# A change to a kernel

A Trainium2 kernel in raw Bass. Each change is traced through the code before it is run; then its result is given, and at the end why.

## The inputs

From the reference program:

~~~python
kernel_name = 'mk_seq_postln_d4_jaxref_r8_1d4ce8'
~~~

The reference program's inputs, by name, type and shape:

~~~text
L0_attn_x: float32 [8, 256, 256]
L0_attn_norm_scale: float32 [256]
L0_attn_in_proj_w: float32 [256, 1284]
L0_attn_conv_weight: float32 [4, 512]
L0_attn_conv_bias: float32 [512]
L0_attn_A_log: float32 [4]
L0_attn_dt_bias: float32 [4]
L0_attn_D: float32 [512]
L0_attn_out_proj_w: float32 [512, 256]
L0_ffn_w_gate: int8 [256, 1024]
L0_ffn_w_up: int8 [256, 1024]
L0_ffn_w_down: int8 [1024, 256]
L0_ffn_s_gate: float32 [1024]
L0_ffn_s_up: float32 [1024]
L0_ffn_s_down: float32 [256]
L1_attn_w_qkv: float32 [256, 6144]
L1_attn_w_o: float32 [2048, 256]
L1_ffn_gate_w: float32 [32, 256]
L1_ffn_Wg: float32 [32, 256, 96]
L1_ffn_Wu: float32 [32, 256, 96]
L1_ffn_Wd: float32 [32, 96, 256]
L1_ffn_cWg: float32 [16, 256, 128]
L1_ffn_cWu: float32 [16, 256, 128]
L1_ffn_cWd: float32 [16, 128, 256]
L2_attn_in_proj_w: float32 [1024, 256]
L2_attn_conv_w: float32 [512, 4]
L2_attn_conv_b: float32 [512]
L2_attn_x_proj_w: float32 [160, 512]
L2_attn_dt_proj_w: float32 [512, 128]
L2_attn_dt_proj_b: float32 [512]
L2_attn_A_log: float32 [512, 16]
L2_attn_D: float32 [512]
L2_attn_out_proj_w: float32 [256, 512]
L2_ffn_w_gate_up: float32 [2048, 256]
L2_ffn_w_proj: float32 [256, 1024]
L3_attn_ln1_g: float32 [256]
L3_attn_ln1_b: float32 [256]
L3_attn_ln2_g: float32 [256]
L3_attn_ln2_b: float32 [256]
L3_attn_wq: float32 [256, 256]
L3_attn_bq: float32 [256]
L3_attn_wkv: float32 [256, 32]
L3_attn_bkv: float32 [32]
L3_attn_wo: float32 [256, 256]
L3_attn_bo: float32 [256]
L3_attn_wfc: float32 [256, 1024]
L3_attn_bfc: float32 [1024]
L3_attn_wproj: float32 [1024, 256]
L3_attn_bproj: float32 [256]
L3_ffn_W_router: float32 [256, 8]
L3_ffn_W_gate: float32 [256, 688]
L3_ffn_W_up: float32 [256, 688]
L3_ffn_W_down: float32 [688, 256]
L3_ffn_sA_gate: float32 [256, 8]
L3_ffn_sB_gate: float32 [8, 688]
L3_ffn_sA_up: float32 [256, 8]
L3_ffn_sB_up: float32 [8, 688]
L3_ffn_sA_down: float32 [688, 8]
L3_ffn_sB_down: float32 [8, 256]
L3_ffn_A_gate: float32 [8, 256, 8]
L3_ffn_B_gate: float32 [8, 8, 688]
L3_ffn_A_up: float32 [8, 256, 8]
L3_ffn_B_up: float32 [8, 8, 688]
L3_ffn_A_down: float32 [8, 688, 8]
L3_ffn_B_down: float32 [8, 8, 256]
L3_ffn_expert_bias: float32 [8]
~~~

## The kernel

This version passes the check below. Parts that the changes do not touch are left out, as marked.

~~~python
from contextlib import ExitStack
import concourse.bass as bass
from concourse import mybir
P = 128
F32 = mybir.dt.float32
F32R = mybir.dt.float32r
BF16 = mybir.dt.bfloat16
I32 = mybir.dt.int32
I8 = mybir.dt.int8
ALU = mybir.AluOpType
ACT = mybir.ActivationFunctionType
AX_X = mybir.AxisListType.X
ITEMS, SEQ, D = 8, 256, 256
NT = SEQ // P
KC = D // P
# ... lines 16 to 18 left out
POOL_DMA_SEMS = range(180, 186)
class Phase:
    def __init__(self, nc, ctx, name, shared):
        self.nc, self.ctx, self.name = nc, ctx, name
        self.X, self.ident, self.half, self.eps = shared.X, shared.ident, shared.half, shared.eps
# ... lines 24 to 27 left out
        self.carrier = self.sb("carrier", [P, 1])
        self.mv = self.sb("mv", [P, NT, 2])
        self.vpe = self.sb("vpe", [P, NT])
        self.rstd = self.sb("rstd", [P, NT])
# ... lines 32 to 37 left out
    def semaphores(self, names):
        return [self.ctx.enter_context(self.nc.semaphore(f"{self.name}_{n}", num=self.free_sems.pop(0))) for n in names.split()]
    def sb(self, n, shape, dt=F32):
        return self.ctx.enter_context(self.nc.sbuf_tensor(f"{self.name}_{n}", shape, dt))
    def ps(self, n):
        return self.ctx.enter_context(self.nc.psum_tensor(f"{self.name}_{n}", [P, 512], F32))
# ... lines 44 to 57 left out
def stage(ph, pool, i):
    pool.wait_ge(ph.x_turned, i)
    ph.nc.gpsimd.tensor_copy(ph.xin[:, :, :], ph.X[:, i]).then_inc(ph.x_staged, 1)
def turn(ph, pe, i, bank=None):
# ... lines 62 to 72 left out
def keep_high(ph, act, i, high, bank=None):
# ... lines 74 to 76 left out
def keep_low(ph, dve, i, high, low, ready, bank=None):
# ... lines 78 to 81 left out
def add_and_stats(ph, dve, i, y, times=None):
# ... lines 83 to 85 left out
        ph.nc.vector.scalar_tensor_tensor(out=ph.r[:, :, :], in0=ph.X[:, i], scalar=times, in1=y,
                                          op0=ALU.mult, op1=ALU.add).then_inc(ph.y_added, 1)
    dve.wait_ge(ph.y_added, i + 1)
    mean_and_variance(ph, dve, i)
def mean_and_variance(ph, dve, i):
    for j in range(NT):
        ph.nc.vector.bn_stats(ph.stats[:, j, :], ph.r[:, j, :]).then_inc(ph.stats_ready, 1)
    dve.wait_ge(ph.stats_ready, (i + 1) * NT)
    ph.nc.vector.memset(ph.carrier[:, :], 0.0)
    for j in range(NT):
        ph.nc.vector.bn_aggr(ph.mv[:, j, :], ph.stats[:, j, :]).then_inc(ph.var_ready, 1)
def rstd(ph, pool, i):
    pool.wait_ge(ph.var_ready, (i + 1) * NT)
    ph.nc.gpsimd.tensor_tensor(ph.vpe[:, :], ph.mv[:, :, 1], ph.eps[:, :], ALU.add).then_inc(ph.eps_added, 1)
    pool.wait_ge(ph.eps_added, i + 1)
    ph.nc.gpsimd.tensor_tensor(ph.rstd[:, :], ph.vpe[:, :], ph.half[:, :], ALU.pow).then_inc(ph.rstd_ready, 1)
def normalize(ph, dve, i):
    dve.wait_ge(ph.rstd_ready, i + 1)
    for j in range(NT):
        ph.nc.vector.tensor_scalar(ph.X[:, i, j], ph.r[:, j, :], ph.mv[:, j, 0:1], ph.rstd[:, j:j + 1],
                                   ALU.subtract, ALU.mult).then_inc(ph.x_done, 1)
def l0_attn(nc, sh, w):
    DI = w["L0_attn_out_proj_w"].shape[0]
# ... lines 109 to 118 left out
    with ExitStack() as ctx:
        ph = Phase(nc, ctx, "l0a", sh)
# ... lines 121 to 163 left out
        yg = ph.sb("yg", [P, NT, DI])
# ... lines 165 to 170 left out
        def _(sp):
# ... lines 172 to 176 left out
                sp.dma_start(Alog[:, j, :], row(w["L0_attn_A_log"])).then_inc(small_loaded, 16)
# ... lines 178 to 183 stand in the diff
        @block.gpsimd
# ... lines 185 to 518 left out
def l0_ffn(nc, sh, w):
    FF = w["L0_ffn_s_gate"].shape[1] * P
    FC = FF // P
    with ExitStack() as ctx:
        ph = Phase(nc, ctx, "l0f", sh)
# ... lines 524 to 538 left out
        NB = 4
        GU = [ph.ps(f"GU{n}") for n in range(NB)]
# ... lines 541 to 552 left out
            def item(i, p, first=False):
                stage(ph, pool, i + 1)
                if not first:
                    rstd(ph, pool, i - 1)
# ... lines 557 to 574 left out
            def item(i, p, first=False):
                pe.wait_ge(ph.xT_ready, i + 1)
                pe.wait_ge(xl_ready, i + 1)
                for f in range(FC):
                    if not first or f >= NB:
                        pe.wait_ge(gu_used, i * FC + f - NB + 1)
                    for half, wt in enumerate((wg, wu)):
                        for kc in range(KC):
                            for x in (xh[p], xl[p]):
                                last = nc.tensor.matmul(GU[f % NB][:, half * SEQ:(half + 1) * SEQ],
                                                        wt[:, kc, f * P:(f + 1) * P], x[:, kc, :],
                                                        start=(kc == 0 and x is xh[p]), stop=(kc == KC - 1 and x is xl[p]))
                    last.then_inc(gu_ready, 1)
                    if f == 1:
                        turn(ph, pe, i + 1)
                    if f == 2 and not first:
                        down(i - 1, 1 - p)
# ... lines 592 to 601 left out
            def item(i, p, first=False):
                for step in range(FC + 1):
                    if step < FC:
                        f = step
                        act.wait_ge(gu_ready, i * FC + f + 1)
                        if not first or f >= 2:
                            act.wait_ge(gu_used, i * FC + f - 1)
                        nc.scalar.activation(gs[:, f % 2, :], GU[f % NB][:, 0:SEQ], ACT.Silu, scale=sg[:, f:f + 1]
                                             ).then_inc(silu_ready, 1)
                    if step >= 1:
                        f = step - 1
                        act.wait_ge(gu_used, i * FC + f + 1)
                        if f == 0:
                            act.wait_ge(ph.y_ready, i - 1 if not first else 0)
                        nc.scalar.copy(ah[p][:, f, :], a[:, f % 2, :]).then_inc(ah_ready, 1)
                    if step == 2:
                        keep_high(ph, act, i + 1, xh[1 - p])
# ... lines 619 to 665 left out
def product(pe, out, parts, first=True, last=True, **more):
# ... lines 667 to 670 left out
def l1_attn(nc, sh, w):
# ... lines 672 to 674 left out
    with ExitStack() as ctx:
        ph = Phase(nc, ctx, "l1a", sh)
# ... lines 677 to 684 left out
        SLOTS = 3
        w_loaded = ph.semaphores(" ".join(f"w_loaded{n}" for n in range(SLOTS)))
# ... lines 687 to 705 left out
        S = [ph.ps(f"S{n}") for n in range(2)]
# ... lines 707 to 744 left out
            def item(i, p, steps, first=False):
                stage(ph, pool, i + 1)
                if not first:
                    rstd(ph, pool, i - 1)
# ... lines 749 to 932 left out
def l1_ffn(nc, sh, w):
    E, _, EI = w["L1_ffn_Wg"].shape
    SE, _, SI = w["L1_ffn_cWg"].shape
    TOPK = 4
    WIDE = E + 8 - TOPK
    SMALL_SCALE = 0.05
    SATURATED = 17.328680
# ... lines 940 to 960 stand in the diff
        dL = ph.sb("dL", [EI, E, D])
        dS = ph.sb("dS", [SI, SE, D])
        tri = ph.sb("tri", [P, P])
        ones = ph.sb("ones", [P, P])
# ... lines 965 to 971 stand in the diff
        left = ph.sb("left", [P, NT, WIDE])
        sel = ph.sb("sel", [P, TT, E])
        run = ph.sb("run", [P, TT + 1, E])
# ... lines 975 to 982 stand in the diff
        su = ph.sb("su", [P, TT])
        rs = ph.sb("rs", [P, TT])
        n_e = ph.sb("n_e", [P, E])
        over = ph.sb("over", [P, E, TT])
# ... lines 987 to 996 left out
        rowp = ph.sb("rowp", [1, P * 4], I32)
        xl = [ph.sb(f"xl{n}", [P, D]) for n in range(XL)]
        xt = [ph.sb(f"xt{n}", [P, KC, P]) for n in range(2)]
        s = [ph.sb(f"s{n}", [P, EI + SI]) for n in range(2)]
# ... lines 1001 to 1011 stand in the diff
        AT = [ph.ps(f"AT{n}") for n in range(2)]
        YP = [ph.ps(f"YP{n}") for n in range(2)]
        LG, RK = GU, AT
        steps = Steps(dve_steps, 0)
        block = ctx.enter_context(nc.Block())
# ... lines 1017 to 1025 stand in the diff
                    for kc in range(KC):
# ... lines 1027 to 1035 left out
            sp.wait_ge(rows_out, 16 * TT * TOPK)
# ... lines 1037 to 1046 left out
            for n in range(YO):
                sp.wait_ge(rows_back[n], 16 * len(range(n, TILES, YO)))
        @block.gpsimd
        def _(pool):
            nc.gpsimd.memset(ones[:, :], 1.0).then_inc(fill_ready, 1)
            nc.gpsimd.memset(lc[:, :, :, E:WIDE], BIG).then_inc(fill_ready, 1)
            for n in range(2):
                nc.gpsimd.memset(a[n][:, :, :], 0.0).then_inc(fill_ready, 1)
            nc.gpsimd.memset(run[:, 0, :], 0.0).then_inc(fill_ready, 1)
            nc.gpsimd.iota(base[:, :], [[ROOM, E]], base=1, channel_multiplier=0,
                           allow_small_or_imprecise_dtypes=True).then_inc(fill_ready, 1)
            nc.gpsimd.iota(thr[:, :], [[P, TT]], base=0, channel_multiplier=0,
# ... lines 1059 to 1071 stand in the diff
                    for k in range(TOPK):
                        nc.gpsimd.indirect_dma_start(
# ... lines 1074 to 1094 stand in the diff
                if i >= 2:
                    pe.wait_ge(kept, i - 1)
                for kc in range(KC):
                    for j in range(NT):
                        last = nc.tensor.transpose(XT[i % 2][:, kc * SEQ + j * P:kc * SEQ + (j + 1) * P],
                                                   sh.X[:, i, j, kc * P:(kc + 1) * P], sh.ident[:, :])
# ... lines 1101 to 1128 left out
            nc.tensor.matmul(YP[0][:, 0:E], ones[:, :], run[:, TT, :], start=True, stop=True).then_inc(count_ready, 1)
            def turn_tile(t):
                pe.wait_ge(x_in[t % XL], 16 * (t // XL + 1))
                if t >= 2:
                    pe.wait_ge(xt_kept, t - 1)
                else:
                    pe.wait_ge(kept, ITEMS)
                for kc in range(KC):
# ... lines 1137 to 1145 stand in the diff
                else:
                    pe.wait_ge(logits_kept, ITEMS * 2)
                for kc in range(KC):
                    nc.tensor.matmul(GU[t % 2][:, 0:2 * EI], xt[t % 2][:, kc, :], wL[:, kc, bass.ds(large, 1), :],
                                     start=(kc == 0), stop=(kc == KC - 1))
                for kc in range(KC):
                    last = nc.tensor.matmul(GU[t % 2][:, 2 * EI:2 * (EI + SI)], xt[t % 2][:, kc, :], wS[:, kc, bass.ds(small, 1), :],
                                            start=(kc == 0), stop=(kc == KC - 1))
                last.then_inc(gu_ready, 1)
            def turn_a(t):
                pe.wait_ge(a_ready, t + 1)
                if t >= 2:
                    pe.wait_ge(aT_kept, t - 1)
                else:
                    pe.wait_ge(idx_ready, ITEMS)
                for n in range(2):
# ... lines 1162 to 1169 stand in the diff
                else:
                    pe.wait_ge(tab_ready, 1)
                nc.tensor.matmul(YP[t % 2][:, 0:D], aT[t % 2][0:EI, 0, :], dL[:, bass.ds(large, 1), :], start=True, stop=False)
                nc.tensor.matmul(YP[t % 2][:, 0:D], aT[t % 2][:, 1, :], dS[:, bass.ds(small, 1), :],
                                 start=False, stop=True).then_inc(down_ready, 1)
            pe.wait_ge(tab_loaded, 32)
# ... lines 1176 to 1186 stand in the diff
                    down(t - 2)
        @block.scalar
        def _(act):
            for i in range(ITEMS):
                act.wait_ge(turned, i + 1)
                if i >= 2:
                    act.wait_ge(logits_ready, i - 1)
# ... lines 1194 to 1214 stand in the diff
                    nc.scalar.copy(yo[q % YO][:, :], YP[q % 2][:, 0:D]).then_inc(y_kept, 1)
# ... lines 1216 to 1222 stand in the diff
                dve.wait_ge(logits_ready, i + 1)
# ... lines 1224 to 1290 left out
            first, room, shift, rank = (last_e[:, n, :] for n in range(4))
# ... lines 1292 to 1306 left out
            for t in range(TILES + 2):
                if t < TILES:
                    dve.wait_ge(silu_ready, t + 1)
                    if t >= 2:
                        dve.wait_ge(a_turned, t - 1)
                    nc.vector.tensor_tensor(a[t % 2][:, 0, 0:EI], s[t % 2][:, 0:EI], GU[t % 2][:, EI:2 * EI], ALU.mult)
                    nc.vector.scalar_tensor_tensor(out=a[t % 2][:, 1, :], in0=s[t % 2][:, EI:EI + SI], scalar=SMALL_SCALE,
                                                   in1=GU[t % 2][:, 2 * EI + SI:2 * (EI + SI)], op0=ALU.mult, op1=ALU.mult
                                                   ).then_inc(a_ready, 1)
                if 1 <= t <= TILES:
                    q = t - 1
                    dve.wait_ge(a_turned, q + 1)
# ... lines 1319 to 1338 stand in the diff
    NS = w["L2_attn_A_log"].shape[1]
    R = w["L2_attn_dt_proj_w"].shape[0]
    UN = 4
# ... lines 1342 to 1351 stand in the diff
         lo_kept, bc_kept, b_turned, b_kept, c_stored, cb_ready, diag_ready, abs_ready, relu_ready, e_ready, w1_ready,
         corr_ready, base_ready, ln_ready, log_ready, delta_ready, dx_ready, dx_turned, dxT_kept, dA_ready, dB_ready,
         scanned, hc_ready, sum_ready, xD_ready, yg_ready, yg_turned, ygT_kept, id64_ready, tap_ready, half_dB) = ph.semaphores(
            "w_loaded small_loaded a_exp a_ready cleared xp_ready conv_step xs_ready z_ready z_kept low_ready lo_kept "
            "bc_kept b_turned b_kept c_stored cb_ready diag_ready abs_ready relu_ready e_ready w1_ready corr_ready "
# ... lines 1357 to 1362 stand in the diff
        wo = ph.sb("wo", [P, FC, D])
# ... lines 1364 to 1371 left out
        delta = [ph.sb(f"delta{n}", [P, FC, SEQ]) for n in range(2)]
# ... lines 1373 to 1377 left out
        bc = ph.sb("bc", [P, SEQ])
        Bt = ph.sb("Bt", [P, NT, NS])
# ... lines 1380 to 1388 stand in the diff
        dB = [ctx.enter_context(nc.psum_tensor(f"l2a_dB{n}", [P, UN * SEQ], F32)) for n in range(2)]
        YS = [ph.ps(f"YS{n}") for n in range(NT)]
        pair_of = lambda t, h: t[:, h * 2:h * 2 + 2, :].rearrange("p a b -> p (a b)")
        flat = lambda t: t[:, :, :].rearrange("p a b -> p (a b)")
        block = ctx.enter_context(nc.Block())
        @block.sync
        def _(sp):
# ... lines 1396 to 1399 left out
            sp.dma_start(wi[:, :, :], w["L2_attn_in_proj_w"].rearrange("(k p) n -> p k n", p=P)).then_inc(w_loaded, 16)
# ... lines 1401 to 1403 left out
            def spread(k, q):
# ... lines 1405 to 1407 left out
                sp.wait_ge(hc_ready, max(k - 1, 0) * NU)
                sp.dma_start(flat(Cb[q]), row(c_dram[q])).then_inc(cb_ready, 16)
# ... lines 1410 to 1412 left out
        def pool_diag(pool, k, q, j):
            pool.wait_ge(b_kept, k + 1)
            if not (isinstance(k, int) and k < 2):
                pool.wait_ge(dB_ready, (k - 1) * NU)
            nc.gpsimd.tensor_tensor(diag[q][:, j], id64[:, None, :].to_broadcast([P, NS, HP]),
                                    Bt[:, j, :, None].to_broadcast([P, NS, HP]), ALU.mult).then_inc(diag_ready, 1)
# ... lines 1419 to 1434 stand in the diff
                    s0 = u % HU * UN
                    h = hb[u % RING]
                    if u == 0:
                        pool.wait_ge(cb_ready, 16 * (i + 1))
# ... lines 1439 to 1445 stand in the diff
                        pool_diag(pool, i + 1, 1 - p, 0)
                    if u == 10 and ahead:
# ... lines 1448 to 1460 stand in the diff
            pe.wait_ge(dxT_kept, k * NT - 1 + pair if not isinstance(k, int) else max(k * NT - 1 + pair, 0))
# ... lines 1462 to 1498 left out
        def pe_dB(pe, i, u, q, first=False):
# ... lines 1500 to 1516 left out
        def pe_sum(pe, i, u, q, first=False):
# ... lines 1518 to 1546 left out
        def _(pe):
# ... lines 1548 to 1566 left out
            def item(i, p, first=False, ahead=2):
                k, q = i + 1, 1 - p
                for u in range(NU):
# ... lines 1570 to 1604 left out
                    if u == 13 and ahead:
# ... lines 1606 to 1618 stand in the diff
                pe_turn_back(pe, ITEMS - 1, j)
# ... lines 1620 to 1668 left out
        def act_keep_yg(act, k, j):
            act.wait_ge(ph.y_ready, k)
            act.wait_ge(yg_turned, k * NT + j + 1)
            nc.scalar.copy(ygT[:, :, j * P:(j + 1) * P], F[0][:, :].rearrange("p (c t) -> p c t", c=FC)).then_inc(ygT_kept, 1)
        def act_keep_x(act, k, q):
            act.wait_ge(ph.x_turned, k + 1)
            nc.scalar.copy(ph.xT[q][:, :, :].rearrange("p k t -> p (k t)"), F[1][:, :]).then_inc(ph.xT_ready, 1)
# ... lines 1676 to 1679 left out
        @block.scalar
# ... lines 1681 to 1694 stand in the diff
            act_ln(act, 0)
# ... lines 1696 to 1698 left out
            act.wait_ge(a_ready, 1)
            def exps(i, u, q, first=False):
# ... lines 1701 to 1710 stand in the diff
                exps(0, u, 0, first=True)
            act_tap(act, 1, 0)
            def item(i, p, first=False, ahead=2):
                k, q = i + 1, 1 - p
                for u in range(NU):
                    if u + LEAD < NU:
# ... lines 1717 to 1737 left out
                    if u == 14 and ahead:
# ... lines 1739 to 1751 stand in the diff
            base = k * TAPS + pair * (TAPS // 2)
            n = 0
            for back in range(1, CONV):
                tap = CONV - 1 - back
                for c in (pair * 2, pair * 2 + 1):
                    if back == 1:
# ... lines 1758 to 1764 left out
        def dve_plus(dve, k, q):
# ... lines 1766 to 1769 left out
            for h in range(2):
                dve.wait_ge(w1_ready, k * 2 + h + 1)
                nc.vector.scalar_tensor_tensor(out=F[h][:, :], in0=pair_of(t2, h), scalar=1.0, in1=F[h][:, :],
                                               op0=ALU.subtract, op1=ALU.subtract).then_inc(corr_ready, 1)
# ... lines 1774 to 1777 left out
        def dve_delta(dve, k, q):
# ... lines 1779 to 1782 left out
            for h in range(2):
# ... lines 1784 to 1797 stand in the diff
                dve.wait_ge(sum_ready, (k + 1) * NU)
                dve.wait_ge(yg_turned, k * NT)
                for j in range(NT):
                    nc.vector.tensor_tensor(yg[:, j, :], YS[j][:, :], sz[q][:, j, :], ALU.mult).then_inc(yg_ready, 1)
# ... lines 1802 to 1804 left out
            def item(i, p, first=False, ahead=2):
                for u in range(NU):
                    dve.wait_ge(dA_ready, i * NU + u + 1)
# ... lines 1808 to 1814 stand in the diff
                    if u == 2 and not first:
                        gate(i - 1, 1 - p)
                    if u == 7 and not first:
                        residual(i - 1)
                    if u == 10 and ahead:
                        dve_plus(dve, i + 1, 1 - p)
                    if u == 11 and not first:
# ... lines 1822 to 1836 stand in the diff
def l2_ffn(nc, sh, w):
    GROUP = 64
    FF = w["L2_ffn_w_proj"].shape[1]
# ... lines 1840 to 1843 left out
    with ExitStack() as ctx:
        ph = Phase(nc, ctx, "l2f", sh)
        (w_loaded, ones_ready, wb_ready, abs_ready, sum_ready, scale_ready, sign_ready, above_ready, signed_ready,
         hat_ready, diff_ready, q_ready, w_turned, w_kept, gu_ready, silu_ready, gu_used, sq_ready, ss_ready, ms_ready,
         inv_ready, xl_ready, ah_ready, al_ready, sq_added) = ph.semaphores(
# ... lines 1849 to 1870 left out
        NB = 4
        GU = [ph.ps(f"GU{n}") for n in range(NB)]
# ... lines 1873 to 1949 left out
            def item(i, p, first=False):
                pe.wait_ge(ph.xT_ready, i + 1)
                pe.wait_ge(xl_ready, i + 1)
                for f in range(FC):
                    if not first or f >= NB:
                        pe.wait_ge(gu_used, i * FC + f - NB + 1)
                    for half in range(2):
                        for kc in range(KC):
                            for x in (xh[p], xl[p]):
                                last = nc.tensor.matmul(GU[f % NB][:, half * SEQ:(half + 1) * SEQ],
                                                        wgu[:, kc, half * FF + f * P:half * FF + (f + 1) * P], x[:, kc, :],
                                                        start=(kc == 0 and x is xh[p]), stop=(kc == KC - 1 and x is xl[p]))
                    last.then_inc(gu_ready, 1)
                    if f == 4:
                        turn(ph, pe, i + 1)
                    if f == 2 and not first:
                        squares(i - 1, 1 - p)
                    if f in (3, 4) and not first:
                        down(i - 1, 1 - p, f - 3)
# ... lines 1969 to 1991 left out
            def item(i, p, first=False):
                for step in range(FC + 1):
                    if step < FC:
                        f = step
                        act.wait_ge(gu_ready, i * FC + f + 1)
                        if not first or f >= 2:
                            act.wait_ge(gu_used, i * FC + f - 1)
                        nc.scalar.activation(gs[:, f % 2, :], GU[f % NB][:, 0:SEQ], ACT.Silu).then_inc(silu_ready, 1)
                    if step >= 1:
                        f = step - 1
                        act.wait_ge(gu_used, i * FC + f + 1)
                        if f == 0 and not first:
                            act.wait_ge(ph.y_ready, i - 1)
                        nc.scalar.copy(ah[p][:, f, :], a[:, f, :]).then_inc(ah_ready, 1)
                    if step == 5:
                        keep_high(ph, act, i + 1, xh[1 - p])
# ... lines 2008 to 2076 left out
def l3_attn(nc, sh, w):
# ... lines 2078 to 2086 left out
    with ExitStack() as ctx:
        ph = Phase(nc, ctx, "l3a", sh)
# ... lines 2089 to 2134 left out
        S = [ph.ps(f"S{n}") for n in range(3)]
# ... lines 2136 to 2140 left out
        def _(sp):
            small = [(g1[:, :], w["L3_attn_ln1_g"]), (b1[:, :], w["L3_attn_ln1_b"]), (g2[:, :], w["L3_attn_ln2_g"]),
# ... lines 2143 to 2188 left out
            def item(i, first=False):
                if not first:
                    second_norm(i - 1)
                rsqrt(pool, var1_ready, eps1_added, rstd1_ready, mv1, vp1, rs1, i + 1)
                pool.wait_ge(r1_ready, i * NT)
                nc.gpsimd.tensor_tensor(wait_carrier[:, :], ph.half[:, 0:1], ph.half[:, 0:1], ALU.add)
                for j in range(NT):
                    nc.gpsimd.tensor_tensor(xb[:, j, :], ph.X[:, i, j], bo[:, :], ALU.add).then_inc(xb_ready, 1)
                keys(pool, i + 1)
                if not first:
                    rstd(ph, pool, i - 1)
# ... lines 2200 to 2479 left out
def l3_ffn(nc, sh, w):
    _, E, R = w["L3_ffn_A_gate"].shape
# ... lines 2482 to 2486 left out
    TOPK = 2
# ... lines 2488 to 2490 left out
    with ExitStack() as ctx:
        ph = Phase(nc, ctx, "l3f", sh)
# ... lines 2493 to 2520 left out
        GU = [ph.ps(f"GU{n}") for n in range(3)]
        LX = ph.ps("LX")
        XT = ph.ps("XT")
# ... lines 2524 to 2704 left out
def program(nc, w, out, phases=None):
    with ExitStack() as ctx:
        sh = Shared()
        sh.X = ctx.enter_context(nc.sbuf_tensor("X", [P, ITEMS + 1, NT, D], F32))
        sh.ident = ctx.enter_context(nc.sbuf_tensor("ident", [P, P], F32))
        sh.half = ctx.enter_context(nc.sbuf_tensor("minus_half", [P, NT], F32))
        sh.eps = ctx.enter_context(nc.sbuf_tensor("eps", [P, NT], F32))
        x_loaded = ctx.enter_context(nc.semaphore("x_loaded"))
# ... lines 2713 to 2718 stand in the diff
            @block.sync
            def _(sp):
                for b in range(ITEMS):
                    sp.dma_start(sh.X[:, b], x_dram[:, b]).then_inc(x_loaded, 16)
                sp.wait_ge(x_loaded, 16 * ITEMS)
            @block.gpsimd
            def _(pool):
                nc.gpsimd.memset(sh.half[:, :], -0.5).then_inc(consts_ready, 1)
                nc.gpsimd.memset(sh.eps[:, :], EPS).then_inc(consts_ready, 1)
                nc.gpsimd.memset(sh.X[:, ITEMS], 0.0).then_inc(consts_ready, 1)
                nc.gpsimd.memset(sh.ident[:, :], 0.0).then_inc(ident_cleared, 1)
# ... lines 2730 to 2765 left out
~~~

## The check

Each version is built for the chip and then run in the instruction-level simulator with its race detector on. The run must end, and the outputs must be finite and agree with the reference within bounds. A version can fail by a data race, a semaphore race, a deadlock, NaN or inf, wrong values, a read of memory that it has not written, or a refusal by the build. The simulator fills memory that was never written with NaN and refuses most reads of bytes that still belong to an earlier tile.

## Change 1, to the kernel above

~~~diff
--- before.py
+++ after.py
@@ -178,6 +178,10 @@
             sp.dma_start(Db[:, :], row(w["L0_attn_D"])).then_inc(small_loaded, 16)
             sp.dma_start(wi[:, :, :], w["L0_attn_in_proj_w"].rearrange("(k p) n -> p k n", p=P)).then_inc(w_loaded, 16)
             sp.dma_start(wo[:, :, :], w["L0_attn_out_proj_w"].rearrange("(k p) n -> p k n", p=P)).then_inc(w_loaded, 16)
+            experts = sh.moe_rows.shape[0] // (ITEMS * SEQ)
+            sp.wait_ge(w_loaded, 32)
+            sp.dma_start(sh.moe_rows.rearrange("(e r) d -> r e d", e=experts)[0:P],
+                         sh.X[:, ITEMS, 0:1, :].to_broadcast([P, experts, D])).then_inc(sh.rows_cleared, 16)
         def inverse_rms(pool, i):
             pool.wait_ge(ms_ready, i + 1)
             nc.gpsimd.tensor_tensor(inv[:, :], ms[:, :], ph.half[:, :], ALU.pow).then_inc(inv_ready, 1)
@@ -940,21 +944,21 @@
     VANISHED = 104.0
     TT = ITEMS * NT
     ROOM = TT * P
-    TILES = (TT * P * TOPK - E) // P + E
-    XL, YO, YG = 6, 4, 4
+    TILES = sh.moe_y.shape[0] // P
+    assert TILES == (TT * P * TOPK - E) // P + E
+    XL, YO = 6, 4
     with ExitStack() as ctx:
         ph = Phase(nc, ctx, "l1f", sh)
         (router_loaded, gate_up_loaded, down_loaded, fill_ready, consts_ready, turned, kept, logits_ready, logits_kept,
          sel_ready, rank_ready, idx_ready, count_ready, tab_ready, tab_stored, tab_loaded, xt_turned, xt_kept,
-         gu_ready, silu_ready, a_ready, a_turned, aT_kept, down_ready, y_kept, summed, sub_ready,
-         ex_ready, cleared, back_ready, dve_steps) = ph.semaphores(
+         gu_ready, silu_ready, a_ready, a_turned, aT_kept, down_ready, y_kept, sub_ready,
+         ex_ready, back_ready, dve_steps) = ph.semaphores(
             "router_loaded gate_up_loaded down_loaded fill_ready consts_ready turned kept logits_ready logits_kept sel_ready "
             "rank_ready idx_ready count_ready tab_ready tab_stored tab_loaded xt_turned xt_kept gu_ready "
-            "silu_ready a_ready a_turned aT_kept down_ready y_kept summed sub_ready ex_ready cleared back_ready dve_steps")
+            "silu_ready a_ready a_turned aT_kept down_ready y_kept sub_ready ex_ready back_ready dve_steps")
         x_in = ph.semaphores(" ".join(f"x_in{n}" for n in range(XL)))
         rows_back = ph.semaphores(" ".join(f"rows_back{n}" for n in range(YO)))
         rows_out = ctx.enter_context(nc.semaphore("moe_rows_out", num=POOL_DMA_SEMS[0]))
-        gathered = [ctx.enter_context(nc.semaphore(f"moe_gathered{n}", num=POOL_DMA_SEMS[1 + n])) for n in range(YG)]
         gw = ph.sb("gw", [P, KC, E])
         wL = ph.sb("wL", [P, KC, E, 2 * EI])
         wS = ph.sb("wS", [P, KC, SE, 2 * SI])
@@ -965,7 +969,6 @@
         base = ph.sb("base", [P, E])
         thr = ph.sb("thr", [P, TT])
         tau = ph.sb("tau", [P, 1])
-        zero = ph.sb("zero", [P, D])
         lr = ph.sb("lr", [P, TT, E])
         lc = ph.sb("lc", [P, 2, NT, WIDE])
         best = ph.sb("best", [P, NT, 8])
@@ -975,8 +978,7 @@
         pos = ph.sb("pos", [P, TT, E])
         top = ph.sb("top", [P, TT, 8])
         idx = ph.sb("idx", [P, TT, TOPK], mybir.dt.uint32)
-        back = ph.sb("back", [P, TT, TOPK], mybir.dt.uint32)
-        wk = ph.sb("wk", [P, TT, TOPK])
+        back, wk = sh.moe_back, sh.moe_wk
         nm = ph.sb("nm", [P, TT])
         ex = ph.sb("ex", [P, TT, E])
         eq = ph.sb("eq", [P, TT, E])
@@ -1001,11 +1003,8 @@
         a = [ph.sb(f"a{n}", [P, 2, P]) for n in range(2)]
         aT = [ph.sb(f"aT{n}", [P, 2, P]) for n in range(2)]
         yo = [ph.sb(f"yo{n}", [P, D]) for n in range(YO)]
-        flat = wL[:, :, :, :].rearrange("p k e i -> p (k e i)")
-        room = NT * TOPK * D
-        yg = [flat[:, n * room:(n + 1) * room].rearrange("p (j k d) -> p j k d", j=NT, k=TOPK) for n in range(YG)]
-        x_rows = nc.dram_tensor("moe_x_rows", ((E + 1) * ROOM, D), F32).ap()
-        y_rows = nc.dram_tensor("moe_y_rows", (TILES * P, D), F32).ap()
+        x_rows = sh.moe_rows
+        y_rows = sh.moe_y
         tab_dram = nc.dram_tensor("moe_tiles", (P, 4), I32).ap()
         XT = [ph.T, ph.Y]
         GU = [ph.ps(f"GU{n}") for n in range(2)]
@@ -1017,9 +1016,6 @@
         @block.sync
         def _(sp):
             sp.dma_start(gw[:, :, :], w["L1_ffn_gate_w"].rearrange("(k p) n -> p k n", p=P)).then_inc(router_loaded, 16)
-            sp.wait_ge(fill_ready, 9)
-            sp.dma_start(x_rows.rearrange("(e r) d -> r e d", r=ROOM)[0:P],
-                         zero[:, None, :].to_broadcast([P, E + 1, D])).then_inc(cleared, 16)
             for dst, name, width in ((wL, "", EI), (wS, "c", SI)):
                 for n, half in ((0, "Wg"), (1, "Wu")):
                     src = w["L1_ffn_" + name + half].rearrange("e (k p) i -> k p e i", p=P)
@@ -1059,13 +1055,12 @@
                            allow_small_or_imprecise_dtypes=True).then_inc(fill_ready, 1)
             nc.gpsimd.iota(tau[:, :], [[0, 1]], base=0, channel_multiplier=1,
                            allow_small_or_imprecise_dtypes=True).then_inc(fill_ready, 1)
-            nc.gpsimd.memset(zero[:, :], 0.0).then_inc(fill_ready, 1)
-            pool.wait_ge(fill_ready, 9)
+            pool.wait_ge(fill_ready, 8)
             nc.gpsimd.affine_select(out=tri[:, :], in_=ones[:, :], compare_op=ALU.is_gt, fill=0.0,
                                     base=0, pattern=[[1, P]], channel_multiplier=-1).then_inc(consts_ready, 1)
             nc.gpsimd.tensor_copy(run[0:1, 0, :], base[0:1, :]).then_inc(consts_ready, 1)
             pool.wait_ge(consts_ready, 2)
-            pool.wait_ge(cleared, 16)
+            pool.wait_ge(sh.rows_cleared, 16)
             for i in range(ITEMS):
                 pool.wait_ge(idx_ready, i + 1)
                 for j in range(NT):
@@ -1074,21 +1069,7 @@
                             out=x_rows, out_offset=bass.IndirectOffsetOnAxis(ap=idx[:, i * NT + j, k:k + 1], axis=0),
                             in_=sh.X[:, i, j, :], in_offset=None).then_inc(rows_out, 16)
             pool.wait_ge(back_ready, 1)
-            for n in range(YO):
-                pool.wait_ge(rows_back[n], 16 * len(range(n, TILES, YO)))
-            for i in range(ITEMS):
-                if i >= YG:
-                    pool.wait_ge(summed, (i - YG + 1) * NT * TOPK)
-                for j in range(NT):
-                    for k in range(TOPK):
-                        nc.gpsimd.indirect_dma_start(
-                            out=yg[i % YG][:, j, k, :], out_offset=None, in_=y_rows,
-                            in_offset=bass.IndirectOffsetOnAxis(ap=back[:, i * NT + j, k:k + 1], axis=0)).then_inc(gathered[i % YG], 16)
-                if i >= 1:
-                    rstd(ph, pool, i - 1)
-            rstd(ph, pool, ITEMS - 1)
-            for n in range(YG):
-                pool.wait_ge(gathered[n], 16 * NT * TOPK * (ITEMS // YG))
+            pool.wait_ge(rows_out, 16 * TT * TOPK)
         @block.tensor
         def _(pe):
             def turn_item(i):
@@ -1137,9 +1118,12 @@
                     last = nc.tensor.transpose(XT[t % 2][:, kc * P:(kc + 1) * P], xl[t % XL][:, kc * P:(kc + 1) * P],
                                                sh.ident[:, :])
                 last.then_inc(xt_turned, 1)
+            expert = {}
+            def choose(t):
+                expert[t] = (pe.value_load(rowp[0:1, 4 * t + 1:4 * t + 2], min_val=0, max_val=E - 1),
+                             pe.value_load(rowp[0:1, 4 * t + 2:4 * t + 3], min_val=0, max_val=SE - 1))
             def gate_up(t):
-                large = pe.value_load(rowp[0:1, 4 * t + 1:4 * t + 2], min_val=0, max_val=E - 1)
-                small = pe.value_load(rowp[0:1, 4 * t + 2:4 * t + 3], min_val=0, max_val=SE - 1)
+                large, small = expert[t]
                 pe.wait_ge(xt_kept, t + 1)
                 if t >= 2:
                     pe.wait_ge(a_ready, t - 1)
@@ -1162,8 +1146,7 @@
                     last = nc.tensor.transpose(AT[t % 2][:, n * P:(n + 1) * P], a[t % 2][:, n, :], sh.ident[:, :])
                 last.then_inc(a_turned, 1)
             def down(t):
-                large = pe.value_load(rowp[0:1, 4 * t + 1:4 * t + 2], min_val=0, max_val=E - 1)
-                small = pe.value_load(rowp[0:1, 4 * t + 2:4 * t + 3], min_val=0, max_val=SE - 1)
+                large, small = expert.pop(t)
                 pe.wait_ge(aT_kept, t + 1)
                 if t >= 2:
                     pe.wait_ge(y_kept, t - 1)
@@ -1176,11 +1159,15 @@
             pe.wait_ge(gate_up_loaded, 16 * 8)
             pe.wait_ge(down_loaded, 16 * 2)
             turn_tile(0)
+            turn_tile(1)
+            choose(0)
             for t in range(TILES + 2):
-                if t + 1 < TILES:
-                    turn_tile(t + 1)
                 if t < TILES:
                     gate_up(t)
+                if t + 1 < TILES:
+                    choose(t + 1)
+                if t + 2 < TILES:
+                    turn_tile(t + 2)
                 if 1 <= t <= TILES:
                     turn_a(t - 1)
                 if t >= 2:
@@ -1194,21 +1181,22 @@
                 nc.scalar.copy(ph.xT[i % 2][:, :, :].rearrange("p k t -> p (k t)"), XT[i % 2][:, :]).then_inc(kept, 1)
             act.wait_ge(sub_ready, 1)
             nc.scalar.activation(ex[:, :, :], ex[:, :, :], ACT.Exp).then_inc(ex_ready, 1)
-            for t in range(TILES + 3):
+            def keep_tile(t):
+                act.wait_ge(xt_turned, t + 1)
+                nc.scalar.copy(xt[t % 2][:, :, :].rearrange("p k t -> p (k t)"), XT[t % 2][:, 0:KC * P]).then_inc(xt_kept, 1)
+            keep_tile(0)
+            keep_tile(1)
+            for t in range(TILES + 2):
                 if t < TILES:
-                    act.wait_ge(xt_turned, t + 1)
+                    act.wait_ge(gu_ready, t + 1)
                     if t >= 2:
-                        act.wait_ge(gu_ready, t - 1)
-                    nc.scalar.copy(xt[t % 2][:, :, :].rearrange("p k t -> p (k t)"), XT[t % 2][:, 0:KC * P]).then_inc(xt_kept, 1)
-                if 1 <= t <= TILES:
-                    q = t - 1
-                    act.wait_ge(gu_ready, q + 1)
-                    if q >= 2:
-                        act.wait_ge(a_ready, q - 1)
-                    nc.scalar.activation(s[q % 2][:, 0:EI], GU[q % 2][:, 0:EI], ACT.Silu)
-                    nc.scalar.activation(s[q % 2][:, EI:EI + SI], GU[q % 2][:, 2 * EI:2 * EI + SI], ACT.Silu).then_inc(silu_ready, 1)
-                if t >= 3:
-                    q = t - 3
+                        act.wait_ge(a_ready, t - 1)
+                    nc.scalar.activation(s[t % 2][:, 0:EI], GU[t % 2][:, 0:EI], ACT.Silu)
+                    nc.scalar.activation(s[t % 2][:, EI:EI + SI], GU[t % 2][:, 2 * EI:2 * EI + SI], ACT.Silu).then_inc(silu_ready, 1)
+                if t + 2 < TILES:
+                    keep_tile(t + 2)
+                if t >= 2:
+                    q = t - 2
                     act.wait_ge(down_ready, q + 1)
                     if q >= YO:
                         act.wait_ge(rows_back[q % YO], 16 * (q // YO))
@@ -1216,7 +1204,7 @@
         @block.vector
         def _(dve):
             steps.begin(0)
-            dve.wait_ge(fill_ready, 9)
+            dve.wait_ge(fill_ready, 8)
             dve.wait_ge(consts_ready, 2)
             for i in range(ITEMS):
                 t0, t1 = i * NT, (i + 1) * NT
@@ -1319,20 +1307,6 @@
                     if q >= 2:
                         dve.wait_ge(down_ready, q - 1)
                     nc.vector.tensor_copy(aT[q % 2][:, :, :].rearrange("p n t -> p (n t)"), AT[q % 2][:, 0:2 * P]).then_inc(aT_kept, 1)
-            for i in range(ITEMS):
-                dve.wait_ge(ph.x_done, i * NT)
-                dve.wait_ge(gathered[i % YG], 16 * NT * TOPK * (i // YG + 1))
-                for k in range(TOPK):
-                    for j in range(NT):
-                        t = i * NT + j
-                        if k:
-                            dve.wait_ge(summed, t // NT * NT * TOPK + (k - 1) * NT + j + 1)
-                        nc.vector.scalar_tensor_tensor(out=ph.r[:, j, :], in0=yg[i % YG][:, j, k, :], scalar=wk[:, t, k:k + 1],
-                                                       in1=ph.r[:, j, :] if k else sh.X[:, i, j], op0=ALU.mult, op1=ALU.add
-                                                       ).then_inc(summed, 1)
-                dve.wait_ge(summed, (i + 1) * NT * TOPK)
-                mean_and_variance(ph, dve, i)
-                normalize(ph, dve, i)
 def l2_attn(nc, sh, w):
     CONV, FC = w["L2_attn_conv_w"].shape[1:]
     DI = FC * P
@@ -1342,10 +1316,12 @@
     HU = NS // UN
     NU = FC * HU
     RING = 8
+    DAS = 6
     LEAD = 4
     LAG = 3
     TAPS = (CONV - 1) * FC
     HP = P // 2
+    TOPK = sh.moe_wk.shape[2]
     with ExitStack() as ctx:
         ph = Phase(nc, ctx, "l2a", sh)
         (w_loaded, small_loaded, a_exp, a_ready, cleared, xp_ready, conv_step, xs_ready, z_ready, z_kept, low_ready,
@@ -1357,6 +1333,10 @@
             "base_ready ln_ready log_ready delta_ready dx_ready dx_turned dxT_kept dA_ready dB_ready scanned hc_ready "
             "sum_ready xD_ready yg_ready yg_turned ygT_kept id64_ready tap_ready half_dB")
         dt_ready = ph.semaphores("dt_ready0 dt_ready1")
+        m_summed, m_stats_ready, m_var_ready, m_eps_added, m_rstd_ready, m_done = ph.semaphores(
+            "m_summed m_stats_ready m_var_ready m_eps_added m_rstd_ready m_done")
+        half_in = [ctx.enter_context(nc.semaphore(f"l2a_half_in{j}", num=POOL_DMA_SEMS[1 + j])) for j in range(NT)]
+        item_in = {k: ctx.enter_context(nc.semaphore(f"l2a_item_in{k}", num=POOL_DMA_SEMS[2 + k])) for k in (1, 2)}
         wi = ph.sb("wi", [P, KC, 2 * DI])
         wx = ph.sb("wx", [P, FC, R + 2 * NS])
         wdt = ph.sb("wdt", [P, DI])
@@ -1380,9 +1360,17 @@
         t1 = ph.sb("t1", [P, FC, SEQ])
         t2 = ph.sb("t2", [P, FC, SEQ])
         dx = cv = t1
-        dA = [ph.sb(f"dA{n}", [P, UN, SEQ]) for n in range(RING)]
+        dA = [ph.sb(f"dA{n}", [P, UN, SEQ]) for n in range(DAS)]
         hb = [ph.sb(f"hb{n}", [P, UN, SEQ]) for n in range(RING)]
         yg = ph.sb("yg", [P, NT, DI])
+        my = [ph.sb(f"my{j}", [P, TOPK, D]) for j in range(NT)]
+        mr = sh.X[:, ITEMS]
+        m_st = ph.sb("m_st", [P, NT, 6])
+        m_mv = ph.sb("m_mv", [P, NT, 2])
+        m_vp = ph.sb("m_vp", [P, NT])
+        m_rs = ph.sb("m_rs", [P, NT])
+        assert UN * SEQ == TOPK * D and RING == 4 + 2 * NT
+        rows_of = lambda k, j: hb[2 + k * NT + j][:, :, :] if k in (1, 2) else my[j][:, :, :]
         ygT = t2
         c_dram = nc.dram_tensor("c_rows", (2, NS * SEQ), F32).ap()
         F = [ph.T, ph.Y]
@@ -1419,16 +1407,38 @@
         def pool_dx(pool, k, q):
             pool.wait_ge(delta_ready, k + 1)
             nc.gpsimd.tensor_tensor(dx[:, :, :], delta[q][:, :, :], xs[:, :, :], ALU.mult).then_inc(dx_ready, 1)
+        def pool_gather(pool, k, j, n):
+            if k >= 3 and n == 0:
+                pool.wait_ge(m_summed, ((k - 1) * NT + j + 1) * TOPK)
+            nc.gpsimd.indirect_dma_start(
+                out=rows_of(k, j)[:, n, :], out_offset=None, in_=sh.moe_y,
+                in_offset=bass.IndirectOffsetOnAxis(ap=sh.moe_back[:, k * NT + j, n:n + 1], axis=0)
+            ).then_inc(item_in[k] if k in (1, 2) else half_in[j], 16)
+        def pool_rstd(pool, k):
+            pool.wait_ge(m_var_ready, (k + 1) * NT)
+            nc.gpsimd.tensor_tensor(m_vp[:, :], m_mv[:, :, 1], ph.eps[:, :], ALU.add).then_inc(m_eps_added, 1)
+            pool.wait_ge(m_eps_added, k + 1)
+            nc.gpsimd.tensor_tensor(m_rs[:, :], m_vp[:, :], ph.half[:, :], ALU.pow).then_inc(m_rstd_ready, 1)
+        def pool_stage(pool, k):
+            pool.wait_ge(m_done, (k + 1) * NT)
+            stage(ph, pool, k)
         @block.gpsimd
         def _(pool):
-            for n in range(RING):
-                nc.gpsimd.memset(dA[n][:, :, 0:1], 0.0).then_inc(cleared, 1)
-            nc.gpsimd.memset(bc[:, :], 0.0).then_inc(cleared, 1)
-            stage(ph, pool, 0)
-            stage(ph, pool, 1)
+            for k in range(3):
+                for j in range(NT):
+                    for n in range(TOPK):
+                        pool_gather(pool, k, j, n)
+                if k == 0:
+                    for n in range(DAS):
+                        nc.gpsimd.memset(dA[n][:, :, 0:1], 0.0).then_inc(cleared, 1)
+                    nc.gpsimd.memset(bc[:, :], 0.0).then_inc(cleared, 1)
+                else:
+                    pool_rstd(pool, k - 1)
+                    pool_stage(pool, k - 1)
             pool.wait_ge(id64_ready, 2)
             for j in range(NT):
                 pool_diag(pool, 0, 0, j)
+            pool_rstd(pool, 2)
             pool_dx(pool, 0, 0)
             def item(i, p, first=False, ahead=2):
                 for u in range(NU):
@@ -1439,7 +1449,7 @@
                     pool.wait_ge(scanned, i * NU + u + 1)
                     nc.gpsimd.tensor_tensor(h[:, :, :], h[:, :, :], Cb[p][:, s0:s0 + UN, :], ALU.mult).then_inc(hc_ready, 1)
                     if u == 1 and ahead == 2:
-                        stage(ph, pool, i + 2)
+                        pool_stage(pool, i + 2)
                     if u == 8 and not first:
                         rstd(ph, pool, i - 1)
                     if u == 9 and ahead:
@@ -1448,13 +1458,12 @@
                         pool_diag(pool, i + 1, 1 - p, 1)
                     if u == 11 and ahead:
                         pool_dx(pool, i + 1, 1 - p)
-            item(0, 0, first=True)
-            item(1, 1)
-            with pool.Fori(1, ITEMS // 2 - 1) as it:
-                for p in range(2):
-                    item(it * 2 + p, p)
-            item(ITEMS - 2, 0, ahead=1)
-            item(ITEMS - 1, 1, ahead=0)
+                    if u < NT * TOPK and i + 3 < ITEMS:
+                        pool_gather(pool, i + 3, u // TOPK, u % TOPK)
+                    if u == 12 and i + 3 < ITEMS:
+                        pool_rstd(pool, i + 3)
+            for i in range(ITEMS):
+                item(i, i % 2, first=i == 0, ahead=min(2, ITEMS - 1 - i))
             rstd(ph, pool, ITEMS - 1)
         def pe_x(pe, k, q, pair):
             pe.wait_ge(ph.xT_ready, k + 1)
@@ -1606,13 +1615,8 @@
                         pe_dx(pe, k)
                     if u >= 14 and ahead == 2:
                         pe_x(pe, i + 2, p, u - 14)
-            item(0, 0, first=True)
-            item(1, 1)
-            with pe.Fori(1, ITEMS // 2 - 1) as it:
-                for p in range(2):
-                    item(it * 2 + p, p)
-            item(ITEMS - 2, 0, ahead=1)
-            item(ITEMS - 1, 1, ahead=0)
+            for i in range(ITEMS):
+                item(i, i % 2, first=i == 0, ahead=min(2, ITEMS - 1 - i))
             for u in range(NU - 2, NU):
                 pe_sum(pe, ITEMS - 1, u, 1)
             for j in range(NT):
@@ -1681,14 +1685,14 @@
         def _(act):
             for a in (0, HP):
                 nc.scalar.copy(id64[a:a + HP, :], sh.ident[a:a + HP, a:a + HP]).then_inc(id64_ready, 1)
-            act_keep_x(act, 0, 0)
             act.wait_ge(small_loaded, 16 * 5)
             nc.scalar.activation(An[:, :, :], An[:, :, :], ACT.Exp).then_inc(a_exp, 1)
+            act_keep_x(act, 0, 0)
             act_tap(act, 0, 0)
             act_tap(act, 0, 1)
             act_silu(act, 0, 0)
             act_keep_x(act, 1, 1)
-            act.wait_ge(cleared, RING + 1)
+            act.wait_ge(cleared, DAS + 1)
             act_low(act, 0)
             act_b(act, 0)
             act_parts(act, 0, 0)
@@ -1701,10 +1705,10 @@
                 c, s0 = u // HU, u % HU * UN
                 if u == 0:
                     act.wait_ge(delta_ready, i + 1)
-                if not first or u >= RING:
-                    act.wait_ge(scanned, i * NU + u - RING + 1)
+                if i * NU + u >= DAS:
+                    act.wait_ge(scanned, i * NU + u - DAS + 1)
                 for n in range(UN):
-                    last = nc.scalar.activation(dA[u % RING][:, n, 1:SEQ], delta[q][:, c, 1:SEQ], ACT.Exp,
+                    last = nc.scalar.activation(dA[(i * NU + u) % DAS][:, n, 1:SEQ], delta[q][:, c, 1:SEQ], ACT.Exp,
                                                 scale=An[:, c, s0 + n:s0 + n + 1])
                 last.then_inc(dA_ready, 1)
             for u in range(LEAD):
@@ -1739,13 +1743,8 @@
                         act_keep_dx(act, k, q)
                     if u == 15 and ahead == 2:
                         act_tap(act, i + 2, 0)
-            item(0, 0, first=True)
-            item(1, 1)
-            with act.Fori(1, ITEMS // 2 - 1) as it:
-                for p in range(2):
-                    item(it * 2 + p, p)
-            item(ITEMS - 2, 0, ahead=1)
-            item(ITEMS - 1, 1, ahead=0)
+            for i in range(ITEMS):
+                item(i, i % 2, first=i == 0, ahead=min(2, ITEMS - 1 - i))
             for j in range(NT):
                 act_keep_yg(act, ITEMS - 1, j)
         def dve_conv(dve, k, pair):
@@ -1784,14 +1783,47 @@
                 dve.wait_ge(log_ready, k * 2 + h + 1)
                 last = nc.vector.tensor_tensor(pair_of(delta[q], h), pair_of(delta[q], h), F[h][:, :], ALU.add)
             last.then_inc(delta_ready, 1)
+        def dve_mix(dve, k, j):
+            if k in (1, 2):
+                dve.wait_ge(item_in[k], 16 * NT * TOPK)
+            else:
+                dve.wait_ge(half_in[j], 16 * TOPK * (k - 1 if k else 1))
+            if k and j == 0:
+                dve.wait_ge(m_done, k * NT)
+            for n in range(TOPK):
+                if n:
+                    dve.wait_ge(m_summed, (k * NT + j) * TOPK + n)
+                nc.vector.scalar_tensor_tensor(out=mr[:, j, :], in0=rows_of(k, j)[:, n, :], scalar=sh.moe_wk[:, k * NT + j, n:n + 1],
+                                               in1=mr[:, j, :] if n else sh.X[:, k, j], op0=ALU.mult, op1=ALU.add
+                                               ).then_inc(m_summed, 1)
+            if j == NT - 1:
+                for h in range(NT):
+                    dve.wait_ge(m_summed, (k * NT + h + 1) * TOPK)
+                    nc.vector.bn_stats(m_st[:, h, :], mr[:, h, :]).then_inc(m_stats_ready, 1)
+                dve.wait_ge(m_stats_ready, (k + 1) * NT)
+                nc.vector.memset(ph.carrier[:, :], 0.0)
+                for h in range(NT):
+                    nc.vector.bn_aggr(m_mv[:, h, :], m_st[:, h, :]).then_inc(m_var_ready, 1)
+        def dve_mix_norm(dve, k):
+            dve.wait_ge(m_rstd_ready, k + 1)
+            for h in range(NT):
+                nc.vector.tensor_scalar(sh.X[:, k, h], mr[:, h, :], m_mv[:, h, 0:1], m_rs[:, h:h + 1],
+                                        ALU.subtract, ALU.mult).then_inc(m_done, 1)
         @block.vector
         def _(dve):
             dve.wait_ge(small_loaded, 16 * 5)
             dve.wait_ge(a_exp, 1)
             nc.vector.tensor_scalar(An[:, :, :], An[:, :, :], -1.0, None, ALU.mult).then_inc(a_ready, 1)
+            for k in range(2):
+                for j in range(NT):
+                    dve_mix(dve, k, j)
+                dve_mix_norm(dve, k)
             for pair in range(2):
                 dve_conv(dve, 0, pair)
+            for j in range(NT):
+                dve_mix(dve, 2, j)
             dve_plus(dve, 0, 0)
+            dve_mix_norm(dve, 2)
             dve_delta(dve, 0, 0)
             dve_conv(dve, 1, 0)
             def gate(k, q):
@@ -1808,7 +1840,7 @@
                     dve.wait_ge(dB_ready, i * NU + u + 1)
                     if not first or u >= RING:
                         dve.wait_ge(sum_ready, i * NU + u - RING + 1)
-                    nc.vector.tensor_tensor_scan(flat(hb[u % RING]), flat(dA[u % RING]), dB[u % 2][:, :], 0.0,
+                    nc.vector.tensor_tensor_scan(flat(hb[u % RING]), flat(dA[(i * NU + u) % DAS]), dB[u % 2][:, :], 0.0,
                                                  ALU.mult, ALU.add).then_inc(scanned, 1)
                     if u == 0 and ahead:
                         dve_conv(dve, i + 1, 1)
@@ -1822,15 +1854,14 @@
                         normalize(ph, dve, i - 1)
                     if u == 12 and ahead:
                         dve_delta(dve, i + 1, 1 - p)
+                    if u in (8, 9) and i + 3 < ITEMS:
+                        dve_mix(dve, i + 3, u - 8)
+                    if u == 14 and i + 3 < ITEMS:
+                        dve_mix_norm(dve, i + 3)
                     if u == 15 and ahead == 2:
                         dve_conv(dve, i + 2, 0)
-            item(0, 0, first=True)
-            item(1, 1)
-            with dve.Fori(1, ITEMS // 2 - 1) as it:
-                for p in range(2):
-                    item(it * 2 + p, p)
-            item(ITEMS - 2, 0, ahead=1)
-            item(ITEMS - 1, 1, ahead=0)
+            for i in range(ITEMS):
+                item(i, i % 2, first=i == 0, ahead=min(2, ITEMS - 1 - i))
             gate(ITEMS - 1, 1)
             residual(ITEMS - 1)
             normalize(ph, dve, ITEMS - 1)
@@ -2713,6 +2744,13 @@
         ident_cleared = ctx.enter_context(nc.semaphore("ident_cleared"))
         consts_ready = ctx.enter_context(nc.semaphore("consts_ready"))
         out_stored = ctx.enter_context(nc.semaphore("out_stored"))
+        sh.rows_cleared = ctx.enter_context(nc.semaphore("rows_cleared"))
+        experts = w["L1_ffn_Wg"].shape[0]
+        sh.moe_rows = nc.dram_tensor("moe_x_rows", ((experts + 1) * ITEMS * SEQ, D), F32).ap()
+        topk = 4
+        sh.moe_y = nc.dram_tensor("moe_y_rows", (((ITEMS * SEQ * topk - experts) // P + experts) * P, D), F32).ap()
+        sh.moe_back = ctx.enter_context(nc.sbuf_tensor("moe_back", [P, ITEMS * NT, topk], mybir.dt.uint32))
+        sh.moe_wk = ctx.enter_context(nc.sbuf_tensor("moe_wk", [P, ITEMS * NT, topk], F32))
         x_dram = w["L0_attn_x"].rearrange("b (j p) n -> p b j n", p=P)
         out_dram = out.rearrange("b (j p) n -> p b j n", p=P)
         with nc.Block() as block:
~~~

### Trace

1. Hunks in order.
- l0_attn: sync waits `w_loaded` 32, then stores `sh.X[:, ITEMS, 0:1]` broadcast into `moe_rows`, incrementing `rows_cleared`.
- l1_ffn setup: `summed`, `cleared`, `gathered`, `zero` and `yg` go; `back`, `wk` and the DRAM rows become shared.
- l1_ffn sync and pool: the clear goes, `fill_ready` becomes 8, and the gathers become a wait on `rows_out`.
- l1_ffn PE: `choose` is split out; tiles are turned two ahead.
- l1_ffn ACT: `keep_tile` runs two ahead; y is kept at lag 2.
- l1_ffn DVE: `fill_ready` 8; the mixing loop is gone.
- l2_attn: `DAS = 6` slots of `dA`, six semaphores plus four pool DMA semaphores, `my`, `mr`, `m_*`, gathers, `dve_mix`, `dve_mix_norm`, an ACT start reorder, and unrolled loops.
- program: the shared objects.

2. Does the clear cover the same rows? ROOM is 16·128 = 2048 = ITEMS·SEQ, so `experts` is E+1 and `[0:P]` gives [128, E+1, 256], as before. The source was set by `memset(sh.X[:, ITEMS], 0.0)` in the first block, and no printed phase before l2_attn writes it. Pool waits `sh.rows_cleared` 16 before the scatters. Sync reads rows only after `rows_out`, so the clear is behind that too.

3. `fill_ready`: ones 1, lc 1, a 2, run 1, base 1, thr 1, tau 1 make 8. Both printed waits say 8. A further wait in the omitted lines cannot be checked.

4. Waits removed from l1_ffn pool. `rows_back` is still awaited by sync (`for n in range(YO)`) before the block ends, so `moe_y` is whole for l2_attn. `back` and `wk` are DVE writes of the earlier block. Removing `yg`, which aliased `wL`, leaves only matmul readers of `wL`.

5. PE and ACT by hand.
- t=0: tiles 0 and 1 turned, `gate_up(0)` needs `xt_kept` 1, then `choose(1)` and `turn_tile(2)`, which needs `xt_kept` 1 (tile 0 left XT[0]).
- ACT t=0: `gu_ready` 1, silu, then `keep_tile(2)` overwrites xt[0], whose reader `gate_up(0)` is covered by `gu_ready` 1.
- Middle t=6: `gate_up(6)` needs `xt_kept` 7 (ACT trip 4) and `a_ready` 5 (DVE trip 4). `turn_tile(8)` needs `xt_kept` 7. `turn_a(5)` needs `a_ready` 6 and `aT_kept` 4. `down(4)` needs `aT_kept` 5 and `y_kept` 3, the latter from ACT trip 4.
- Last: t=TILES+1 does `down(TILES-1)`; ACT's last q is the same.

No wait points forward. Sync's load/store interleaving is left out, so whether tile t+2 loads before the store of t-2 is undecided; six `xl` slots leave room.

6. `choose` keeps (large, small) for at most four tiles, eight values, popped in `down`. `rowp` is read after `tab_loaded` 32. Nothing printed bounds the registers below eight.

7. Gather buffers in l2_attn. Item 0 uses my[0], my[1]; item 1 hb[4], hb[5]; item 2 hb[6], hb[7]; later items my[j]. The asserts hold: 4·256 = 4·256 and 8 = 4+4. The first scans into hb[4..7] come on DVE after `dve_mix(2, ·)`, which waited `item_in` 128 and `m_summed`. For k=3, j=0, pool waits `m_summed` (2·2+0+1)·4 = 20, after item 0's reads of my[0]. For k=4 it waits 28, i.e. `dve_mix(3,0)`.

8. Could mixed increments satisfy `half_in`? For j: k=0 gives 64, k=3 gives 128, and the wait is 64·(k-1) = 128; k=7 waits 384, from six batches. The next batch starts only after the mix that saw the previous total. Each wait is therefore for everything issued. The Trainium skill's DMA page warns that two DMAs sharing a semaphore blur partial counts; none is used here. Indices 1 to 4 of the six `POOL_DMA_SEMS` fit.

9. `mr` is single. `dve_mix(k, 0)` waits `m_done` k·NT, so the previous norm has finished. `m_mv` and `m_rs` are rewritten only after that norm, since `m_var_ready` for k follows `m_done` for k-1. `m_vp` is covered by the same chain. Every n>0 waits for the prior sum; `bn_stats` waits for each half, `bn_aggr` for stats. The DVE rule against unsynchronised read-after-write is respected.

10. Startup cycle? DVE waits `a_exp` before mixing, and `act_keep_x(0)` would need mixing. ACT now does the Exp first, so that cycle is absent. Pool: gathers 0, memsets, gathers 1, rstd(0), stage(0), gathers 2, rstd(1), stage(1), diag(0), rstd(2), dx(0). DVE: mix/norm 0 and 1, conv 0, mix 2, plus, norm 2, delta. Norm 2 needs pool past diag(0), hence `b_kept` 1, which ACT makes before `act_parts`; `delta_ready` is needed only after rstd(2). The start resolves.

11. Steady state, item i.
- DVE u=8 needs pool gathers u=0..3 and u=9 needs those to u=7; those need scans up to index 7 only, already issued.
- Pool u=11 needs delta, from DVE u=12; pool u=12 rstd needs the mix at u=9; DVE u=14 norm needs pool u=12.
- `pool_stage(i+2)` at u=1 needs norm i+2, done in item i-1 at u=14 (before the items for i=0).
- Last: i=4 mixes item 7; i=5 stages 7; i=6 has ahead 1.

12. `dA` ring of 6: g = i·16+u; ACT waits `scanned` g-5, i.e. scan g-6 done; scan uses the same modulus. The first wait is g=6. Column 0 is cleared in six slots, and `DAS + 1` = 7 increments match. ACT iteration u now needs scan u-2 rather than u-4. DVE u=12 delta needs logs from ACT by iteration 14; `act_keep_dx` stands at 14 and itself follows delta, so the logs are earlier. Placement of the `w1` and second tap steps is omitted.

13. After l2_attn, `X[:, ITEMS]` holds finite residuals, not zero. l2_ffn stages it as item 8, whose results are unused in the printed lines.

14. Space: `dA` frees 8192 B per partition and `my` takes 8192; `m_*` adds 48+16+8+8 = 80, the shared tensors 512. The total cannot be formed. Six more phase semaphores come from `free_sems`, whose length is not printed.

15. Weighing. No printed line yields a race, a stall or a wrong read. The riskiest access is the gather of item 3 onto my[j], closed by `pool.wait_ge(m_summed, ((k - 1) * NT + j + 1) * TOPK)`. What remains is omitted placement under the shorter `dA` ring and of sync's tile loads and stores (deadlock), and space, semaphore or PE register supply (refusal). A pass is forecast.

Verdict before the run: it passes the check (chance of passing: 77 in 100).

### Result

The version passed the check. It also gave the right result on a Trainium2 chip.

## Why change 1 passed

A near version failed with a data race:

~~~text
RaceCondition: Single-core race (core 0)
WRITE(X) without proper synchronization with prior op READ(X) which is DVE instruction #2534, but this WRITE is only synchronized with DVE instructions through #2533.
[cut]
~~~

From that version to this one:

~~~diff
--- before.py
+++ after.py
@@ -1789,4 +1789,6 @@
             else:
                 dve.wait_ge(half_in[j], 16 * TOPK * (k - 1 if k else 1))
+            if k and j == 0:
+                dve.wait_ge(m_done, k * NT)
             for n in range(TOPK):
                 if n:
~~~

The place most easily broken is the single residual buffer `mr = sh.X[:, ITEMS]`. `dve_mix_norm(k - 1)` reads `mr[:, h, :]`, and the first product of `dve_mix(k, 0)` writes `mr[:, 0, :]`.

At the start `dve_mix_norm(dve, 0)` is followed directly by `dve_mix(dve, 1, 0)`. The other wait there, `item_in[1]` at 128, counts gathers that the Pool queue issues before `pool_rstd(pool, 0)`, so it says nothing about the norm.

What keeps it right is `dve.wait_ge(m_done, k * NT)` under `if k and j == 0`. Both `tensor_scalar` reads of the previous item increment `m_done`, so the value 2k means that all of them have finished.

The near version lacks exactly those two lines. Its message reports a WRITE(X) not ordered behind a READ(X) on DVE itself, instruction #2534. The likely pair is a `tensor_scalar` of `dve_mix_norm` and the first `scalar_tensor_tensor` of the next `dve_mix`; the message names neither.

The deciding rule, that queue order on DVE does not order a write behind an earlier read, comes from the message together with the repair: the printed message does not name the engine of the WRITE, and the added wait stands on DVE. The Trainium skill's VectorE page measures the read-after-write case without a semaphore; it does not measure this write-after-read case. The near version on a chip: not run.

The trace in hindsight. The forecast was right. Step 9 decided it: it names `mr` as single and closes the reuse with the `m_done` wait at k·NT, the line the near version lacks. Step 15 called the gather onto `my[j]` the riskiest access; the near version's run shows a failure on `mr`.

The result settles the open doubts of steps 5, 6, 12 and 14 for this build and run: tile load order, PE registers, the six-slot `dA` ring, space and semaphore supply. Steps 3, 5, 12 and 14 rested partly on lines left out; the claim in step 12 that the logs come before iteration 14 was an inference from such lines.

To carry over. When a change gives successive items one shared scratch buffer on VectorE, check that a wait or an explicit drain orders the first write for the next item behind the last reads of the previous item, even on the same engine. A wait for the new input data does not cover it if that data can arrive before those reads.
